# A change to a kernel

A Trainium2 kernel in raw Bass. Each change is traced through the code before it is run; then its result is given, and at the end why.

## The inputs

From the reference program:

~~~python
kernel_name = 'mk_gnn_resnorm_d2_gnn_r8_4d85a6'
~~~

The reference program's inputs, by name, type and shape:

~~~text
x: float32 [6250, 128]
src: int32 [200000]
dst: int32 [200000]
L0_gnn_W: float32 [128, 128]
L0_gnn_att: float32 [1, 4, 64]
L1_gnn_linA_w: float32 [3, 128, 256]
L1_gnn_linA_b: float32 [3, 128]
L1_gnn_linB_w: float32 [3, 1, 128]
L1_gnn_linB_b: float32 [3, 1]
L1_gnn_lin_w: float32 [3, 128, 256]
L1_gnn_lin_b: float32 [3, 128]
L1_gnn_gamma: float32 [2, 128]
L1_gnn_beta: float32 [2, 128]
L1_gnn_final_w: float32 [128, 128]
L1_gnn_final_b: float32 [128]
~~~

## The kernel

This version passes the check below. Parts that the changes do not touch are left out, as marked.

~~~python
from contextlib import ExitStack, contextmanager
import numpy as np
import concourse.bass as bass
from concourse import mybir
F32 = mybir.dt.float32
I32 = mybir.dt.int32
BF16 = mybir.dt.bfloat16
ALU = mybir.AluOpType
ACT = mybir.ActivationFunctionType
P = 128
T = 4
GE = P * T
W = 32
S = 3
H = 4
U = 8
NB = 125
BU = 5
BL = 2 * BU
# ... lines 20 to 24 left out
C_ID, C_A2, C_A1, C_LH, C_LP, C_B, C_AB = (P * n for n in range(7))
C_BB, C_LB, C_GA, C_BE = (P * 7 + n for n in range(4))
PW = P * 7 + 4
# ... lines 28 to 35 left out
def reached(k0, off, n, done=None):
    if done is not None and not done["ahead"]:
        return False
    return not isinstance(k0, int) or k0 + off >= n
def node_steps(eng, turns, order, per=BU):
    def step(turn, off, new=True):
        for lag, stage in order:
            if reached(turn * per, off, lag) and (new or off < lag):
                stage(turn, off - lag)
    for turn in range(2):
        for off in range(per):
            step(turn, off)
    with eng.Fori(2, turns) as turn:
        for off in range(per):
            step(turn, off)
    for off in range(max(lag for lag, stage in order)):
        step(turns, off, new=False)
# ... lines 53 to 55 left out
def gnn_kernel(nc, x, src, dst, W0, att, linA_w, linA_b, linB_w, linB_b, lin_w, lin_b, gamma, beta, final_w, final_b,
               out):
    N, D = x.shape
# ... lines 59 to 67 left out
    NT = N // (NB * BU)
    CT = N // (CH * BU)
    NA = N + W
    TW = 2 * D
    AC = max(NA, N // NB * TW // 2)
# ... lines 73 to 77 left out
    T0 = nc.dram_tensor("gat_rows", (N, TW), F32, kind="Internal").ap()
    SI = nc.dram_tensor("gat_si", (NA * H, 1), F32, kind="Internal").ap()
    T1 = nc.dram_tensor("mp_rows", (N, TW), F32, kind="Internal").ap()
# ... lines 81 to 84 left out
    with ExitStack() as ctx:
# ... lines 86 to 89 left out
        PS = [ctx.enter_context(nc.psum_tensor(f"ps{n}", [P, 512], F32)) for n in range(8)]
        xT = sb("xT", [P, N])
        mh = sb("mh", [P, NA])
        acc = sb("acc", [P, 2, AC])
        hT = mh[:, 0:N]
# ... lines 95 to 114 left out
        G = sb("G", [P, U, T * TW])
# ... lines 116 to 145 left out
        tbl = room(0, TW)
        xblk = room(BU * TW, D)
        atile = room(BL * TW, D)
        hblk = room(BL * TW + BU * D, NB)
        rows_all = acc[:, :, :].rearrange("p s n -> p (s n)")
        a3_all = acc[:, :, :].bitcast(BF16).rearrange("p s n -> p (s n)")
        si_all = weighted[:, :, :].rearrange("p a b -> p (a b)")[:, 0:NT * BU * H]
        yblk = atile[:, :, 0:NB]
        gblk = ring[:, 5:8, :].rearrange("p a b -> p (a b)")[:, 0:BU * 2 * NB].rearrange("p (u s n) -> p u s n", u=BU, s=2)
        xrows = room(0, D)
        x1rows = room(BU * D, D)
# ... lines 157 to 166 left out
        cur = sb("cur", [P, PW])
        wraw = G[:, :, :].rearrange("p u c -> p (u c)")[:, 0:L * 4 * D].rearrange("p (l c) -> p l c", l=L)
        fwraw = G[:, :, :].rearrange("p u c -> p (u c)")[:, L * 4 * D:L * 4 * D + D]
        xall = G[:, :, :].rearrange("p u c -> p (u c)")[:, U * T * TW - NT * BU * D:U * T * TW] \
            .rearrange("p (b c) -> p b c", c=D)
        fwT = sb("fwT", [P, D])
        fbcol = sb("fbcol", [P, 1])
# ... lines 174 to 178 left out
        ident = sb("ident", [P, P])
# ... lines 180 to 246 left out
            return dict(ahead=False, rows=lambda k, off: (x_rows, w * 64 + 64),
                                   window=lambda k, off: (x_win, w * 32 + 32), **sems)
        ln_blk = sem("ln_blk")
        ln_numT = sem("ln_numT")
        ln_den = sem("ln_den")
        ln_rden = sem("ln_rden")
        ln_gat = sem("ln_gat")
        ln_y = sem("ln_y")
        ln_st = sem("ln_st")
        ln_mv = sem("ln_mv")
        ln_sd = sem("ln_sd")
        ln_rs = sem("ln_rs")
        ln_rows = sem("ln_rows")
        ln_x1T = sem("ln_x1T")
        ln_x1 = sem("ln_x1")
        ln_h = sem("ln_h")
        l_cur = sem("l_cur")
        l_blk = sem("l_blk")
        l_kept = sem("l_kept")
        l_ablk = sem("l_ablk")
        l_a_ps = sem("l_a_ps")
        l_ahi = sem("l_ahi")
        l_arem = sem("l_arem")
        l_amid = sem("l_amid")
        l_alo = sem("l_alo")
        l_tab_ps = sem("l_tab_ps")
        l_rows = sem("l_rows")
        l_hrows = sem("l_hrows")
        l_emb_ps = sem("l_emb_ps")
        l_emb = sem("l_emb")
        l_stats = sem("l_stats")
        l_bn = sem("l_bn")
        l_ms = sem("l_ms")
        l_sd = sem("l_sd")
        l_clear = sem("l_clear")
        f_lin = sem("f_lin")
        f_y = sem("f_y")
        f_yT = sem("f_yT")
        f_st = sem("f_st")
        f_mv = sem("f_mv")
        f_sd = sem("f_sd")
        f_rs = sem("f_rs")
        f_nm = sem("f_nm")
        f_out = sem("f_out")
# ... lines 291 to 296 stand in the diff
            return bass.ds(turn * (BU * CH) + off * CH, CH)
        block = ctx.enter_context(nc.Block())
        def windows_before(eng, q):
            eng.wait_ge(x_total, L + 1)
            return eng.value_load(windows[0:1, bass.ds(q, 1)], min_val=0, max_val=MAXW)
        @contextmanager
        def extra_windows(eng, q):
            before = windows_before(eng, q)
            total = windows_before(eng, 1)
            with eng.If(total > 0):
                eng.wait_ge(x_counted, 1)
                eng.sem_inc(waited, 1)
                with eng.Fori(0, NG) as g:
                    count = eng.value_load(more[0:1, bass.ds(g, 1)], min_val=0, max_val=N // W)
                    earlier = eng.value_load(first[0:1, bass.ds(g, 1)], min_val=0, max_val=MAXW)
                    base = eng.value_load(base_sb[0:1, bass.ds(g, 1)], min_val=0, max_val=N - 1)
                    with eng.If(count > 0):
                        with eng.Fori(0, count) as k:
                            yield Window(g=g, node=(base + k * W + W).with_bounds(min_val=W, max_val=N - 1),
                                                  n=earlier + k, w=before + earlier + k, q=q, k=k)
                eng.wait_ge(x_free, before + total + (q + 1))
                eng.sem_inc(waited, 1)
        @block.sync
        def _(sp):
            sp.wait_ge(pads_filled, 2)
            for tile, lst in ((dstI, dst), (srcI, src)):
                sp.dma_start(tile[0:QF, :], lst[0:QF * QW].rearrange("(q e) -> q e", e=QW)).then_inc(edges_loaded, 16)
                sp.dma_start(tile[QF:QF + 1, 0:E - QF * QW],
                             lst[QF * QW:E].rearrange("(q e) -> q e", q=1)).then_inc(edges_loaded, 16)
            def col(ap):
                return ap.rearrange("(p o) -> p o", o=1)
            with nc.allow_non_contiguous_dma(reason="columns of small weights"):
                sp.dma_start(rhs0[:, 0:D], W0).then_inc(weights_loaded, 16)
                for h in range(H):
                    for ij, lo in ((0, C), (1, 0)):
                        sp.dma_start(acol[C * h:C * h + C, ij:ij + 1],
                                     col(att[0, h, lo:lo + C])).then_inc(weights_loaded, 16)
                sp.dma_start(wraw[:, :, 0:2 * D], linA_w.rearrange("l k c -> k l c")).then_inc(weights_loaded, 16)
                sp.dma_start(wraw[:, :, 2 * D:4 * D], lin_w.rearrange("l k c -> k l c")).then_inc(weights_loaded, 16)
                sp.dma_start(fwraw, final_w).then_inc(weights_loaded, 16)
                sp.dma_start(fbcol[:, :], col(final_b)).then_inc(weights_loaded, 16)
                sp.dma_start(params[:, :, C_B:C_B + D],
                             linB_w.rearrange("l o k -> (o l) k").partition_broadcast(P)).then_inc(weights_loaded, 16)
# ... lines 340 to 354 left out
            with sp.Fori(0, NT) as it:
                for u in range(BU):
                    sp.wait_ge(tbl_made, it * (3 * BU) + (3 * u + 3))
                    sp.dma_start(T0[bass.ds(it * (NB * BU) + u * NB, NB), :],
                                 tbl[0:NB, u, 0:TW]).then_inc(tbl_out[u], 16)
# ... lines 360 to 390 left out
            def load_x(turn, off):
# ... lines 392 to 394 left out
                sp.dma_start(xrows[0:NB, u, :],
                             x[nodes(turn, off, BL), :]).then_inc(x_in[u], 16)
            sp.wait_ge(gat["acc"], NG)
            node_steps(sp, NT // 2, ((0, load_x),), BL)
            with sp.Fori(0, L) as l:
                kl = l * NG
                km = kl + windows_before(sp, l)
                with sp.Fori(0, NT // 2) as it:
                    for half in range(2):
                        sp.wait_ge(l_rows, l * (NT * BU) + it * BL + (half * BU + BU))
                        sp.wait_ge(l_hrows, l * (NT * BU) + it * BL + (half * BU + BU))
                        sp.dma_start(T1[bass.ds(it * (NB * BL) + half * NB * BU, NB * BU), :]
                                     .rearrange("(b n) c -> n b c", n=NB),
                                     rows_all[0:NB, row(it, half * BU, TW, 0, BU * TW)]
                                     .rearrange("n (b c) -> n b c", c=TW)).then_inc(tbl_out[half], 16)
                with sp.Fori(0, NT // 2) as it:
                    for half in range(2):
                        sp.wait_ge(l_alo, l * (NT * BU) + it * BL + (half * BU + BU))
                        sp.dma_start(A3[bass.ds(it * (NB * BL) + half * NB * BU, NB * BU), :]
                                     .rearrange("(b n) c -> n b c", n=NB),
                                     a3_all[0:NB, row(it, half * BU, S * D, 0, BU * S * D)]
# ... lines 416 to 448 left out
        def _(pool):
# ... lines 450 to 466 left out
            def gather_extra(table, at):
                pool.wait_ge(x_idx, at.w + 1)
                pool.sem_inc(waited, 1)
                for t in range(T):
                    pool.indirect_dma_start(
                        out=G[:, 0, TW * t:TW * (t + 1)], out_offset=None, in_=table,
# ... lines 473 to 475 left out
            for off in range(U):
                gather(T0, TW, 0, off, 0, None)
            with pool.Fori(1, NG // U) as turn:
                k0 = turn * U
                for off in range(U):
                    gather(T0, TW, k0, off, k0, (gat["R"], k0 + (off - U + 1)))
            with extra_windows(pool, 0) as at:
                gather_extra(T0, at)
            def ln_residual(turn, off):
# ... lines 485 to 487 left out
                nc.gpsimd.tensor_tensor(grows[0:NB, u, :], grows[0:NB, u, :], xrows[0:NB, u, :], ALU.add).then_inc(ln_y, 1)
            node_steps(pool, NT // 2, ((5, ln_residual),), BL)
            with pool.Fori(0, L) as l:
# ... lines 491 to 494 left out
                for off in range(U):
                    gather(T1, TW, 0, off, kl + NG, None)
                with pool.Fori(1, NG // U) as turn:
                    k0 = turn * U
                    for off in range(U):
                        gather(T1, TW, k0, off, kl + k0 + NG, (mp["agg"], km + k0 + (off - U + 1)))
# ... lines 501 to 503 left out
        def _(act):
# ... lines 505 to 507 left out
            for l in range(L):
                act.wait_ge(weightsT_ps, l + 2)
                nc.scalar.copy(params[:, l, C_A2:C_A2 + 4 * D], PS[1 + l][:, :]).then_inc(weightsT_kept, 1)
            def table_xT(turn, off):
# ... lines 512 to 516 left out
                nc.scalar.copy(hblk[:, u, :], PS[u][:, 0:NB]).then_inc(xT_blk, 1)
            def table_save(turn, off):
                act.wait_ge(xT_blk, turn * BU + (off + 1))
                nc.scalar.copy(xT[:, nodes(turn, off)], hblk[:, off % BU, :]).then_inc(xT_saved, 1)
            node_steps(act, NT, ((1, table_xT), (2, table_save)))
            def copy_idx(k0, off):
                nc.scalar.copy(idx[:, T * (off % U):T * (off % U) + T],
# ... lines 524 to 533 left out
            def gat_den4(k0, off, done=gat):
# ... lines 535 to 537 left out
                nc.scalar.copy(den4[:, off % 2, :], PS[6 + off % 2][0:H, 0:W]).then_inc(done["den4"], 1)
# ... lines 539 to 542 left out
                    act.wait_ge(done["den"], k0 + (off - 1))
                    act.wait_ge(done["R"], k0 + (off - 1))
                act.wait_ge(done["al"][3], k0 + (off + 1))
                nc.scalar.activation(ex[:, off % 2, :].rearrange("p (s c) -> p s c", c=C),
                                     al[:, off % 2, 3, :].unsqueeze(2).to_broadcast([P, T * H, C]),
                                     ACT.Exp).then_inc(done["ex"], 1)
            def idx_slot_past(k0, off, before):
                act.wait_ge(gathered[(off + LOOKAHEAD) % U], before + 64 * ((off + LOOKAHEAD) // U))
            def gat_step(k0, off, new=True):
                if new:
                    if reached(k0, off, U - LOOKAHEAD):
                        idx_slot_past(k0, off, 8 * k0)
                    copy_idx(k0, off + LOOKAHEAD)
                    gat_pen(k0, off)
                if reached(k0, off, 2) and (new or off < 2):
                    gat_exp(k0, off - 2)
                if reached(k0, off, 3):
                    gat_den4(k0, off - 3)
            for off in range(U):
                gat_step(0, off)
            with act.Fori(1, NG // U) as turn:
                k0 = turn * U
                for off in range(U):
                    gat_step(k0, off)
            for off in range(3):
                gat_step(NG, off, new=False)
            def copy_idx_extra(at):
                act.wait_ge(x_free, at.w + (at.q + 1))
                nc.scalar.copy(xidx[:, :], idx_all[:, bass.ds(at.g * T, T)]).then_inc(x_idx, 1)
            with extra_windows(act, 0) as at:
                copy_idx_extra(at)
                for stage in (gat_pen, gat_exp, gat_den4):
                    stage(NG + at.n, 0, one_by_one(gat_sems, at.w))
            def ln_block(turn, off):
                n = turn * BL
                if reached(n, off, BU):
                    act.wait_ge(ln_numT, n + (off - BU + 1))
                nc.scalar.copy(gblk[:, off % BU, :, :], acc[:, :, nodes(turn, off, BL)]).then_inc(ln_blk, 1)
            def ln_sqrt(turn, off):
                n, u = turn * BL, off % BU
                if reached(n, off, BU):
                    act.wait_ge(ln_rs, n + (off - BU + 1))
                act.wait_ge(ln_mv, n + (off + 1))
# ... lines 586 to 594 stand in the diff
                kl = l * NG
                km = kl + windows_before(act, l)
                act.wait_ge(l_cur, l + 1)
                act.sem_inc(waited, 1)
                lb = l * (NT * BU)
                def keep(turn, off):
                    act.wait_ge(l_blk, turn * BL + lb + (off + 1))
                    nc.scalar.copy(hT[:, nodes(turn, off, BL)], hblk[:, off % BU, :]).then_inc(l_kept, 1)
                def h_rows(turn, off):
# ... lines 604 to 610 stand in the diff
                for off in range(U - LOOKAHEAD):
                    idx_ahead(0, off)
                def a_high(turn, off):
                    act.wait_ge(l_a_ps, turn * BL + lb + (off + 1))
                    nc.scalar.copy(a3_all[0:NB, row(turn, off, S * D, 0)], PS[off % BU][0:NB, 0:D]).then_inc(l_ahi, 1)
                def a_middle(turn, off):
                    act.wait_ge(l_arem, turn * BL + lb + (off + 1))
                    nc.scalar.copy(a3_all[0:NB, row(turn, off, S * D, D)], atile[0:NB, off % BU, :]).then_inc(l_amid, 1)
                for half in range(2):
                    act.wait_ge(tbl_out[half], l * (8 * NT) + 24 * NT)
                act.sem_inc(waited, 1)
                node_steps(act, NT // 2, ((2, a_high), (4, a_middle)), BL)
                def gate_of(k0, off, done=mp):
                    act.wait_ge(done["logit"], km + k0 + (off + 1))
                    nc.scalar.activation(gate[:, off % 4, :], logit[:, off % 4, :], ACT.Sigmoid,
                                         bias=cur[:, C_BB:C_BB + 1]).then_inc(done["gate"], 1)
                def step(k0, off, new=True):
                    if reached(k0, off, U - LOOKAHEAD) and new:
                        idx_ahead(k0, off)
                    if reached(k0, off, 1):
                        gate_of(k0, off - 1)
                for off in range(U):
                    step(0, off)
                with act.Fori(1, NG // U) as turn:
                    k0 = turn * U
                    for off in range(U):
                        step(k0, off)
                step(NG, 0, new=False)
                with extra_windows(act, l + 1) as at:
                    copy_idx_extra(at)
                    gate_of(NG + at.n, 0, one_by_one(mp_sems, at.w))
                def relu(turn, off):
                    act.wait_ge(l_emb_ps, turn * BU + l * (CT * BU) + (off + 1))
                    nc.scalar.activation(hT[:, chunk(turn, off)], PS[off % BU][:, 0:CH], ACT.Relu,
                                         bias=cur[:, C_LB:C_LB + 1]).then_inc(l_emb, 1)
                node_steps(act, CT, ((1, relu),))
                act.wait_ge(l_bn, l * 4 + 2)
                nc.scalar.activation(mv[:, 2:3], mv[:, 1:2], ACT.Sqrt, bias=epsc[:, 0:1]).then_inc(l_sd, 1)
            def f_scale(turn, off):
                n, u = turn * BL, off % BU
                if reached(n, off, BU):
                    act.wait_ge(out_done[u], turn * 32 + 16 * (off // BU))
                act.wait_ge(f_nm, n + (off + 1))
# ... lines 654 to 661 left out
            node_steps(act, NT // 2, ((6, f_scale), (4, f_sqrt)), BL)
        @block.vector
        def _(dve):
# ... lines 665 to 682 left out
            then(v.tensor_scalar(ident[:, :], iotaF[:, 0:P], pF[:, 0:1], None, ALU.is_equal))
# ... lines 684 to 721 left out
            then(v.tensor_copy(fwT[:, :], PS[0][:, D:2 * D]))
            assert done[0] == PREP_WT
            for l in range(L):
                then(v.tensor_copy(params[:, l, C_ID:C_ID + P], ident[:, :]))
# ... lines 726 to 733 left out
            def table_x(turn, off):
# ... lines 735 to 737 left out
                v.tensor_single_scalar(xblk[0:NB, u, :].unsqueeze(1), xall[0:NB, bass.ds(n + off, 1), :], 0.0,
                                       ALU.add).then_inc(x_blk, 1)
            def table_rows(turn, off):
# ... lines 741 to 744 left out
                v.tensor_single_scalar(tbl[0:NB, u, 0:D], PS[u][0:NB, P:P + D], 0.0, ALU.add).then_inc(tbl_made, 1)
                v.tensor_single_scalar(tbl[0:NB, u, D:2 * D].rearrange("n (w h) -> n w h", h=H),
                                       PS[u][0:NB, P + D:P + D + H].unsqueeze(1).to_broadcast([NB, W, H]), 0.0,
                                       ALU.add).then_inc(tbl_made, 1)
                v.tensor_single_scalar(si_all[0:NB, bass.ds(n * H + off * H, H)], PS[u][0:NB, P + D + H:P + D + 2 * H], 0.0,
                                       ALU.add).then_inc(tbl_made, 1)
            for u in range(BU):
                dve.wait_ge(x_in[u], 16)
            node_steps(dve, NT, ((0, table_x), (3, table_rows)))
# ... lines 754 to 756 left out
            v.tensor_reduce(shift[32:33, :], R[32:33, 0, 0:NG], mybir.AxisListType.X, ALU.add).then_inc(more_copied, 1)
# ... lines 758 to 786 left out
            def gat_mx(k0, off, done=gat):
# ... lines 788 to 795 left out
                v.tensor_tensor_reduce(junk[:, :], PS[off % 2][:, :], pen[:, off % 2, :], 1.0, -BIG, ALU.add, ALU.max,
                                       m[:, 0:1]).then_inc(done["mx"], 1)
            def gat_mxs(k0, off, done=gat):
                m, w = mx[:, off % 4, :], off % 4
                dve.wait_ge(done["mx"], k0 + (off + 1))
                v.tensor_tensor(m[:, 1:2], m[:, 0:1], sm[:, w, 0, 0:1], ALU.add).then_inc(done["mxs"], 1)
# ... lines 802 to 830 left out
            def gat_e8s(k0, off, done=gat):
# ... lines 832 to 834 left out
                v.tensor_reduce(e8[:, off % 2, :, :],
                                PS[2 + off % 2][:, 0:T * S * 2 * H].rearrange("p (t s c) -> p t c s", t=T, s=S),
                                mybir.AxisListType.X, ALU.add).then_inc(done["e8s"], 1)
            def views(off):
                return e8[:, off % 2, :, :], al[:, off % 2, :, :].rearrange("p s (t h) -> p s t h", t=T)
            def gat_al0(k0, off, done=gat):
# ... lines 841 to 844 left out
                v.tensor_tensor(a[:, 0, :, :], e[:, :, 0:H], Grows[:, off % U, :, D:D + H],
                                ALU.add).then_inc(done["al"][0], 1)
# ... lines 847 to 893 left out
            def gat_acc(k0, off, done=gat):
                t2 = tt[:, off % 2, :, :].rearrange("p a (s n) -> p a s n", s=2)
                dve.wait_ge(done["tt"], 2 * k0 + (2 * off + 2))
                v.tensor_tensor(held["run"], t2[:, 0, :, :], t2[:, 1, :, :], ALU.add).then_inc(done["acc"], 1)
# ... lines 898 to 937 left out
            with dve.If(total > 0):
# ... lines 939 to 942 left out
                while d < NG:
                    added(v.tensor_copy(sums[1 - n][:, 0:d], sums[n][:, 0:d]))
                    added(v.tensor_tensor(sums[1 - n][:, d:NG], sums[n][:, d:NG], sums[n][:, 0:NG - d], ALU.add))
# ... lines 946 to 961 left out
            def ln_dens(turn, off):
# ... lines 963 to 966 left out
                v.tensor_single_scalar(dens[0:NB, u, 0, :], PS[u][0:NB, P:P + H], 1e-16, ALU.add).then_inc(ln_den, 1)
# ... lines 968 to 983 left out
                dve.wait_ge(ln_y, n + (off + 1))
                if reached(n, off, BU):
                    dve.wait_ge(ln_mv, n + (off - BU + 1))
                v.bn_stats(bst[0:NB, u, :], grows[0:NB, u, :]).then_inc(ln_st, 1)
            def ln_mean_var(turn, off):
                n, u = turn * BL, off % BU
                dve.wait_ge(ln_st, n + (off + 1))
                if reached(n, off, BU):
                    dve.wait_ge(ln_rows, n + (off - BU + 1))
                dve.sem_inc(waited, 1)
                v.bn_aggr(bmv[0:NB, u, :], bst[0:NB, u, :]).then_inc(ln_mv, 1)
            def ln_deviation(turn, off):
                n, u = turn * BL, off % BU
                dve.wait_ge(ln_sd, n + (off + 1))
                if reached(n, off, BU):
                    dve.wait_ge(ln_rows, n + (off - BU + 1))
                v.reciprocal(brs[0:NB, u, :], bsd[0:NB, u, :]).then_inc(ln_rs, 1)
            def ln_scale(turn, off):
                n, u = turn * BL, off % BU
                dve.wait_ge(ln_rs, n + (off + 1))
                if reached(n, off, BU):
                    dve.wait_ge(ln_x1T, n + (off - BU + 1))
                v.tensor_scalar(x1rows[0:NB, u, :], grows[0:NB, u, :], bmv[0:NB, u, 0:1], brs[0:NB, u, :],
                                ALU.subtract, ALU.mult).then_inc(ln_rows, 1)
            node_steps(dve, NT // 2, ((8, ln_deviation), (6, ln_stats), (9, ln_scale), (2, ln_dens), (7, ln_mean_var),
                                      (3, ln_recip), (4, ln_divide)), BL)
            dve.wait_ge(ln_x1, NT * BU)
            dve.wait_ge(ln_h, NT * BU)
            dve.sem_inc(l_bn, 1)
            with dve.Fori(0, L) as l:
                kl = l * NG
                km = kl + windows_before(dve, l)
                dve.wait_ge(l_bn, l * 4 + 1)
                v.tensor_copy(cur[:, :], params[:, bass.ds(l, 1), :].rearrange("p o c -> p (o c)")).then_inc(l_cur, 1)
                dve.wait_ge(l_cur, l + 1)
                dve.sem_inc(waited, 1)
                lb = l * (NT * BU)
                def normed(turn, off):
                    n = turn * BL + lb
                    if reached(turn * BL, off, BU):
                        dve.wait_ge(l_tab_ps, n + (off - BU + 1))
                        dve.wait_ge(l_kept, n + (off - BU + 1))
                    v.tensor_scalar(hblk[:, off % BU, :], hT[:, nodes(turn, off, BL)], bn[:, 0:1], bn[:, 1:2], ALU.mult,
                                    ALU.add).then_inc(l_blk, 1)
# ... lines 1028 to 1036 stand in the diff
                        dve.wait_ge(l_a_ps, n + (off - BU + 1))
                    v.tensor_single_scalar(hblk[:, off % BU, :], hT[:, nodes(turn, off, BL)], 0.0,
                                           ALU.add).then_inc(l_ablk, 1)
                def a_rest(turn, off):
                    n, u = turn * BL + lb, off % BU
                    if reached(turn * BL, off, BU):
                        dve.wait_ge(l_alo, n + (off - BU + 1))
                    dve.wait_ge(l_ahi, n + (off + 1))
                    v.tensor_tensor(atile[0:NB, u, :], PS[u][0:NB, 0:D], a3_all[0:NB, row(turn, off, S * D, 0)],
                                    ALU.subtract).then_inc(l_arem, 1)
                def a_low(turn, off):
                    dve.wait_ge(l_amid, turn * BL + lb + (off + 1))
                    v.tensor_tensor(a3_all[0:NB, row(turn, off, S * D, 2 * D)], atile[0:NB, off % BU, :],
                                    a3_all[0:NB, row(turn, off, S * D, D)], ALU.subtract).then_inc(l_alo, 1)
                dve.wait_ge(l_tab_ps, lb + NT * BU)
                dve.wait_ge(l_kept, lb + NT * BU)
                dve.sem_inc(waited, 1)
                node_steps(dve, NT // 2, ((5, a_low), (0, again), (3, a_rest)), BL)
                for half in range(2):
                    dve.wait_ge(a_out[half], l * (8 * NT) + 8 * NT)
                dve.sem_inc(waited, 1)
                v.memset(acc[:, 0, 0:NA], 0.0).then_inc(l_clear, 1)
                def mp_selT(k0, off, done=mp):
                    if reached(k0, off, 4, done):
                        dve.wait_ge(done["hk"], km + k0 + (off - 3))
                    dve.wait_ge(*done["window"](kl + k0, off))
                    make_selT(k0, off, selT16, S * W, pF[0:S * W, 5:6], done["selT"])
                def mp_sel(k0, off, done=mp):
                    make_sel(k0, off, done["sel"])
                def mp_hidden(k0, off, done=mp):
                    dve.wait_ge(*done["rows"](kl + k0, off))
                    if reached(k0, off, 2, done):
                        dve.wait_ge(done["logit"], km + k0 + (off - 1))
                    dve.wait_ge(done["hk"], km + k0 + (off + 1))
                    v.tensor_tensor(pen[:, off % 2, :].rearrange("p (t c) -> p t c", t=T),
                                    PS[off % 2][:, :].rearrange("p (t c) -> p t c", t=T),
                                    Grows[:, off % U, :, D:2 * D], ALU.add).then_inc(done["hidden"], 1)
                def mp_logit(k0, off, done=mp):
                    if reached(k0, off, 1, done):
                        dve.wait_ge(done["logit"], km + k0 + off)
                    if reached(k0, off, 4, done):
                        dve.wait_ge(done["gate"], km + k0 + (off - 3))
                    dve.wait_ge(done["hidden"], km + k0 + (off + 1))
                    for t in range(T):
                        v.scalar_tensor_tensor(junk[:, P * t:P * t + P], pen[:, off % 2, P * t:P * t + P], 0.0,
                                               cur[:, C_B:C_B + D], ALU.max, ALU.mult,
# ... lines 1083 to 1090 left out
                def mp_E(k0, off, done=mp):
# ... lines 1092 to 1095 left out
                    v.tensor_tensor(run, run, PS[2 + off % 2][:, 0:W], ALU.add).then_inc(done["acc"], 1)
# ... lines 1097 to 1099 left out
                        if reached(k0, off, lag) and (new or off < lag):
                            stage(k0, off - lag)
                load_bases(0, 0, U)
                dve.wait_ge(l_clear, l + 1)
                for off in range(U):
                    step(0, off)
                with dve.Fori(1, NG // U) as turn:
                    k0 = turn * U
                    load_bases(k0, -U, U)
                    for off in range(U):
                        step(k0, off)
                load_bases(NG, -U, 0)
                for off in range(4):
                    step(NG, off, new=False)
                dve.wait_ge(mp["acc"], km + NG)
                dve.sem_inc(x_free, 1)
                with extra_windows(dve, l + 1) as at:
                    now, k0 = one_by_one(mp_sems, at.w), NG + at.n
                    dve.wait_ge(x_free, at.w + (at.q + 1))
                    base[0] = at.node
                    make_extra_sel(at, selT16, S * W, pF[0:S * W, 5:6], now["selT"], now["sel"], now["window"](0, 0))
                    for stage in (mp_hidden, mp_logit, mp_C, mp_E):
                        stage(k0, 0, now)
                    dve.wait_ge(now["acc"], km + k0 + 1)
                    dve.sem_inc(x_free, 1)
                def emb_stats(turn, off):
                    dve.wait_ge(l_emb, turn * BU + l * (CT * BU) + (off + 1))
                    v.bn_stats(stats[:, bass.ds(turn * BU + off, 1), :].rearrange("p o s -> p (o s)"),
                               hT[:, chunk(turn, off)]).then_inc(l_stats, 1)
                node_steps(dve, CT, ((2, emb_stats),))
                dve.wait_ge(l_stats, l * (CT * BU) + CT * BU)
                dve.sem_inc(waited, 1)
                v.bn_aggr(mv[:, 0:2], stats[:, :, :].rearrange("p n s -> p (n s)")).then_inc(l_bn, 1)
                dve.wait_ge(l_sd, l + 1)
                v.reciprocal(mv[:, 3:4], mv[:, 2:3]).then_inc(l_bn, 1)
                dve.wait_ge(l_bn, l * 4 + 3)
                v.tensor_tensor(bn[:, 0:1], mv[:, 3:4], cur[:, C_GA:C_GA + 1], ALU.mult).then_inc(l_bn, 1)
                dve.wait_ge(l_bn, l * 4 + 4)
                v.tensor_tensor(mv[:, 2:3], mv[:, 0:1], bn[:, 0:1], ALU.mult).then_inc(l_ms, 1)
                dve.wait_ge(l_ms, l + 1)
                v.tensor_tensor(bn[:, 1:2], cur[:, C_BE:C_BE + 1], mv[:, 2:3], ALU.subtract).then_inc(l_bn, 1)
            def f_residual(turn, off):
                n, u = turn * BL, off % BU
# ... lines 1143 to 1149 stand in the diff
                dve.wait_ge(f_yT, turn * BL + (off + 1))
                v.bn_stats(bst[0:NB, u, :], PS[u][0:NB, 0:D]).then_inc(f_st, 1)
            def f_mean_var(turn, off):
                u = off % BU
                dve.wait_ge(f_st, turn * BL + (off + 1))
                dve.sem_inc(waited, 1)
                v.bn_aggr(bmv[0:NB, u, :], bst[0:NB, u, :]).then_inc(f_mv, 1)
            def f_deviation(turn, off):
                n, u = turn * BL, off % BU
                if reached(n, off, BU):
                    dve.wait_ge(f_out, n + (off - BU + 1))
                dve.wait_ge(f_sd, n + (off + 1))
                v.reciprocal(brs[0:NB, u, :], bsd[0:NB, u, :]).then_inc(f_rs, 1)
            def f_shift(turn, off):
                u = off % BU
                dve.wait_ge(f_rs, turn * BL + (off + 1))
                v.scalar_tensor_tensor(bnm[0:NB, u, :], bmv[0:NB, u, 0:1], -1.0, brs[0:NB, u, :], ALU.mult,
                                       ALU.mult).then_inc(f_nm, 1)
            node_steps(dve, NT // 2, ((6, f_shift), (1, f_residual), (3, f_stats), (5, f_deviation), (4, f_mean_var)), BL)
        @block.tensor
        def _(pe):
            mm, tr = nc.tensor.matmul, nc.tensor.transpose
            pe.wait_ge(prep, PREP_IDENT)
            pe.wait_ge(weights_loaded, 16 * NW)
            tr(PS[0][:, 0:D], rhs0[:, 0:D], ident[:, :])
            tr(PS[0][:, D:2 * D], fwraw, ident[:, :]).then_inc(weightsT_ps, 1)
            for l in range(L):
                for n, c in enumerate((D, 0, 2 * D, 3 * D)):
                    i = tr(PS[1 + l][:, n * D:n * D + D], wraw[:, l, c:c + D], ident[:, :])
                i.then_inc(weightsT_ps, 1)
            for n, lst in enumerate((relF, srcF)):
                pe.wait_ge(prep, (PREP_REL, PREP_SRC)[n])
                for t in range(T):
                    if n:
                        pe.wait_ge(prep, PREP_SRC + t + 1)
                    for c in range(CQ):
                        i = tr(PS[4 + t][:, P * c:P * c + QP],
                               lst[:, GE * c:GE * c + GE].rearrange("q (p t) -> q p t", t=T)[:, :, t],
                               ident[0:QP, 0:QP])
                    i.then_inc(edgesT_ps, 1)
            pe.wait_ge(prep, PREP_WT)
            mm(PS[0][:, 2 * D:2 * D + 2 * H], WT[:, :], ablk[:, :], start=True, stop=True).then_inc(wa_ps, 1)
            pe.wait_ge(prep, PREP_WA)
            pe.wait_ge(weightsT_kept, L)
            def table_turn(turn, off):
# ... lines 1195 to 1198 left out
                tr(PS[u][:, 0:NB], xblk[0:NB, u, :], ident[0:NB, 0:NB]).then_inc(xT_ps, 1)
            def table_gat(turn, off):
                n, u = turn * BU, off % BU
                pe.wait_ge(xT_blk, n + (off + 1))
                mm(PS[u][0:NB, P:P + D + 2 * H], hblk[:, u, :], rhs0[:, :], start=True, stop=True).then_inc(t0_ps, 1)
            node_steps(pe, NT, ((1, table_turn), (2, table_gat)))
            def gat_sjT(k0, off, done=gat):
# ... lines 1206 to 1208 left out
                for t in range(T):
                    i = tr(PS[off % 2][:, P * t:P * t + P], Grows[:, off % U, t, D:2 * D], ident[:, :])
                i.then_inc(done["sjT"], 1)
            def gat_e8(k0, off, done=gat):
# ... lines 1213 to 1218 left out
                for t in range(T):
                    mm(PS[2 + b][:, S * 2 * H * t:S * 2 * H * t + S * 2 * H], selT16[:, off % 4, P * t:P * t + P],
                       rhs16[:, b, :, :].rearrange("p s c -> p (s c)"), start=True, stop=True)
                pe.wait_ge(done["dg"], k0 + (off + 1))
                for s in range(S):
                    i = mm(PS[2 + b][:, P:P + W], headrep[:, :], dg[:, b, s, :], start=(s == 0), stop=(s == S - 1))
                i.then_inc(done["e8"], 1)
            def gat_den(k0, off, done=gat):
                b = off % 2
                if reached(k0, off, 2, done):
                    pe.wait_ge(done["den4"], k0 + (off - 1))
                pe.wait_ge(done["sel"], k0 + (off + 1))
                pe.wait_ge(done["ex"], k0 + (off + 1))
                for t in range(T):
                    i = mm(PS[6 + b][0:H, 0:W], ex[:, b, D * t:D * t + D:C], sel[:, off % U, W * t:W * t + W],
                           start=(t == 0), stop=(t == T - 1))
                i.then_inc(done["den"], 1)
            def gat_nd(k0, off, done=gat):
                b = off % 2
                if reached(k0, off, 2, done):
                    pe.wait_ge(done["tt"], 2 * k0 + (2 * off - 2))
                pe.wait_ge(done["den4"], k0 + (off + 1))
                mm(PS[4 + b][:, W:2 * W], rep4[:, :], den4[:, b, :], start=True, stop=True)
                pe.wait_ge(done["R"], k0 + (off + 1))
                for t in range(T):
                    i = mm(PS[4 + b][:, 0:W], R[:, b, D * t:D * t + D], sel[:, off % U, W * t:W * t + W],
                           start=(t == 0), stop=(t == T - 1))
                i.then_inc(done["nd"], 1)
            def gat_step(k0, off, new=True):
                if new:
                    gat_sjT(k0, off)
                for lag, stage in ((3, gat_den), (4, gat_nd), (1, gat_e8)):
                    if reached(k0, off, lag) and (new or off < lag):
                        stage(k0, off - lag)
            for off in range(U):
                gat_step(0, off)
            with pe.Fori(1, NG // U) as turn:
                k0 = turn * U
                for off in range(U):
                    gat_step(k0, off)
            for off in range(4):
                gat_step(NG, off, new=False)
            with extra_windows(pe, 0) as at:
                for stage in (gat_sjT, gat_e8, gat_den, gat_nd):
                    stage(NG + at.n, 0, one_by_one(gat_sems, at.w))
            def ln_turn(turn, off):
                n, u = turn * BL, off % BU
                if reached(n, off, BU):
                    pe.wait_ge(ln_gat, n + (off - BU + 1))
                pe.wait_ge(ln_blk, n + (off + 1))
                tr(PS[u][0:NB, 0:D], gblk[:, u, 0, :], ident[:, :])
# ... lines 1270 to 1280 stand in the diff
                km = kl + windows_before(pe, l)
                pe.wait_ge(l_cur, l + 1)
                pe.sem_inc(waited, 1)
                lb = l * (NT * BU)
                def table(turn, off):
# ... lines 1286 to 1295 stand in the diff
                    n, u = turn * BL + lb, off % BU
                    if reached(turn * BL, off, BU):
                        pe.wait_ge(l_arem, n + (off - BU + 1))
                    pe.wait_ge(l_ablk, n + (off + 1))
                    mm(PS[u][0:NB, 0:D], hblk[:, u, :], cur[:, C_A1:C_A1 + D], start=True, stop=True).then_inc(l_a_ps, 1)
                pe.wait_ge(l_hrows, lb + NT * BU)
                pe.sem_inc(waited, 1)
                node_steps(pe, NT // 2, ((1, table_a),), BL)
                def mp_hk(k0, off, done=mp):
                    if reached(k0, off, 2, done):
                        pe.wait_ge(done["hidden"], km + k0 + (off - 1))
                    pe.wait_ge(*done["window"](kl + k0, off))
                    pe.wait_ge(done["selT"], km + k0 + (off + 1))
                    for t in range(T):
                        i = mm(PS[off % 2][:, D * t:D * t + D], selT16[0:S * W, off % 4, P * t:P * t + P],
                               awin[:, off % 4, :], start=True, stop=True)
                    i.then_inc(done["hk"], 1)
                def mp_agg(k0, off, done=mp):
                    if reached(k0, off, 2, done):
                        pe.wait_ge(done["acc"], km + k0 + (off - 1))
                    pe.wait_ge(done["selw"], km + k0 + (off + 1))
                    for t in range(T):
                        i = mm(PS[2 + off % 2][:, 0:W], Grows[:, off % U, t, 0:D], selw[:, off % 4, W * t:W * t + W],
                               start=(t == 0), stop=(t == T - 1))
                    i.then_inc(done["agg"], 1)
                def step(k0, off, new=True):
                    if reached(k0, off, 3) and (new or off < 3):
                        mp_agg(k0, off - 3)
                    if new:
                        mp_hk(k0, off)
                for off in range(U):
                    step(0, off)
                with pe.Fori(1, NG // U) as turn:
                    k0 = turn * U
                    for off in range(U):
                        step(k0, off)
                for off in range(3):
                    step(NG, off, new=False)
                with extra_windows(pe, l + 1) as at:
                    for stage in (mp_hk, mp_agg):
                        stage(NG + at.n, 0, one_by_one(mp_sems, at.w))
                pe.wait_ge(mp["acc"], km + NG)
                pe.sem_inc(waited, 1)
                def emb(turn, off):
                    n, c = turn * BU + l * (CT * BU), chunk(turn, off)
                    if reached(turn * BU, off, BU):
                        pe.wait_ge(l_emb, n + (off - BU + 1))
                    mm(PS[off % BU][:, 0:CH], cur[:, C_LH:C_LH + D], hT[:, c], start=True, stop=False)
                    mm(PS[off % BU][:, 0:CH], cur[:, C_LP:C_LP + D], acc[:, 0, c], start=False,
# ... lines 1345 to 1354 stand in the diff
                    pe.wait_ge(f_out, n + (off - BU + 1))
                pe.wait_ge(f_y, n + (off + 1))
                tr(PS[u][0:NB, 0:D], yblk[:, u, :], ident[:, :]).then_inc(f_yT, 1)
            pe.wait_ge(l_emb, L * CT * BU)
            node_steps(pe, NT // 2, ((0, f_linear), (2, f_turn)), BL)
_INS = ["x", "src", "dst", "L0_gnn_W", "L0_gnn_att", "L1_gnn_linA_w", "L1_gnn_linA_b", "L1_gnn_linB_w",
        "L1_gnn_linB_b", "L1_gnn_lin_w", "L1_gnn_lin_b", "L1_gnn_gamma", "L1_gnn_beta", "L1_gnn_final_w",
        "L1_gnn_final_b"]
def kernel(**inputs):
    import concourse.bacc as bacc
    from concourse.bass_utils import run_bass_kernel_spmd
    nc = bacc.Bacc("TRN2", target_bir_lowering=False, num_devices=1)
    arrays, args = {}, []
    for name in _INS:
        a = np.ascontiguousarray(inputs[name])
        arrays[f"in_{name}"] = a
        args.append(nc.dram_tensor(f"in_{name}", a.shape, mybir.dt.from_np(a.dtype), kind="ExternalInput").ap())
    shape = arrays["in_x"].shape
    args.append(nc.dram_tensor("out_0", shape, F32, kind="ExternalOutput").ap())
    gnn_kernel(nc, *args)
    r = run_bass_kernel_spmd(nc, [arrays], core_ids=[0])
    return r.results[0]["out_0"]
~~~

## The check

Each version is built for the chip and then run in the instruction-level simulator with its race detector on. The run must end, and the outputs must be finite and agree with the reference within bounds. A version can fail by a data race, a semaphore race, a deadlock, NaN or inf, wrong values, a read of memory that it has not written, or a refusal by the build. The simulator fills memory that was never written with NaN and refuses most reads of bytes that still belong to an earlier tile.

## Change 1, to the kernel above

~~~diff
--- before.py
+++ after.py
@@ -291,6 +291,10 @@
         out_done = [sem(f"out_done{n}") for n in range(BU)]
         def nodes(turn, off, per=BU):
             return bass.ds(turn * (per * NB) + off * NB, NB)
+        def spare(off):
+            return BU + off % BU % (8 - BU)
+        def spare_since(off):
+            return next(n for n in range(1, BU + 1) if spare(off - n) == spare(off))
         def row(turn, off, width, lo, n=D):
             return bass.ds(turn * (BL * width) + (off * width + lo), n)
         def chunk(turn, off):
@@ -586,9 +590,9 @@
                 nc.scalar.activation(bsd[0:NB, u, :], bmv[0:NB, u, 1:2], ACT.Sqrt, bias=epsc[0:NB, 0:1]).then_inc(ln_sd, 1)
             def ln_to_x1(turn, off):
                 act.wait_ge(ln_x1T, turn * BL + (off + 1))
-                nc.scalar.copy(xT[:, nodes(turn, off, BL)], PS[5 + off % 2][:, 0:NB]).then_inc(ln_x1, 1)
+                nc.scalar.copy(xT[:, nodes(turn, off, BL)], PS[spare(off)][:, 0:NB]).then_inc(ln_x1, 1)
             def ln_to_h(turn, off):
-                nc.scalar.copy(hT[:, nodes(turn, off, BL)], PS[5 + off % 2][:, 0:NB]).then_inc(ln_h, 1)
+                nc.scalar.copy(hT[:, nodes(turn, off, BL)], PS[spare(off)][:, 0:NB]).then_inc(ln_h, 1)
             act.wait_ge(gat["acc"], NG)
             node_steps(act, NT // 2, ((0, ln_block), (7, ln_sqrt), (10, ln_to_x1), (10, ln_to_h)), BL)
             with act.Fori(0, L) as l:
@@ -604,7 +608,7 @@
                     n, u = turn * BL + lb, off % BU
                     act.wait_ge(l_tab_ps, n + (off + 1))
                     nc.scalar.copy(rows_all[0:NB, row(turn, off, TW, 0)], PS[u][0:NB, 0:D]).then_inc(l_hrows, 1)
-                node_steps(act, NT // 2, ((2, h_rows), (1, keep)), BL)
+                node_steps(act, NT // 2, ((3, h_rows), (1, keep)), BL)
                 def idx_ahead(k0, off):
                     idx_slot_past(k0, off, 8 * kl + 8 * k0 + 8 * NG)
                     copy_idx(k0, off + LOOKAHEAD)
@@ -1028,9 +1032,9 @@
                 def c_rows(turn, off):
                     n = turn * BL + lb
                     dve.wait_ge(l_tab_ps, n + (off + 1))
-                    v.tensor_tensor(rows_all[0:NB, row(turn, off, TW, D)], PS[5 + off % 2][0:NB, 0:D],
+                    v.tensor_tensor(rows_all[0:NB, row(turn, off, TW, D)], PS[spare(off)][0:NB, 0:D],
                                     cur[0:NB, C_AB:C_AB + D], ALU.add).then_inc(l_rows, 1)
-                node_steps(dve, NT // 2, ((2, c_rows), (0, normed)), BL)
+                node_steps(dve, NT // 2, ((3, c_rows), (0, normed)), BL)
                 def again(turn, off):
                     n = turn * BL + lb
                     if reached(turn * BL, off, BU):
@@ -1143,7 +1147,7 @@
                 if reached(n, off, BU):
                     dve.wait_ge(f_yT, n + (off - BU + 1))
                 dve.wait_ge(f_lin, n + (off + 1))
-                v.scalar_tensor_tensor(yblk[:, u, :], PS[5 + off % 2][:, 0:NB], fbcol[:, 0:1], xT[:, nodes(turn, off, BL)], ALU.add,
+                v.scalar_tensor_tensor(yblk[:, u, :], PS[spare(off)][:, 0:NB], fbcol[:, 0:1], xT[:, nodes(turn, off, BL)], ALU.add,
                                        ALU.add).then_inc(f_y, 1)
             def f_stats(turn, off):
                 u = off % BU
@@ -1270,11 +1274,12 @@
                 mm(PS[u][0:NB, P:P + H], gblk[:, u, 1, :], dsel[:, :], start=True, stop=True).then_inc(ln_numT, 1)
             def ln_back(turn, off):
                 n, u = turn * BL, off % BU
-                if reached(n, off, 2):
-                    pe.wait_ge(ln_x1, n + (off - 1))
-                    pe.wait_ge(ln_h, n + (off - 1))
+                since = spare_since(off)
+                if reached(n, off, since):
+                    pe.wait_ge(ln_x1, n + (off - since + 1))
+                    pe.wait_ge(ln_h, n + (off - since + 1))
                 pe.wait_ge(ln_rows, n + (off + 1))
-                tr(PS[5 + off % 2][:, 0:NB], x1rows[0:NB, u, :], ident[0:NB, 0:NB]).then_inc(ln_x1T, 1)
+                tr(PS[spare(off)][:, 0:NB], x1rows[0:NB, u, :], ident[0:NB, 0:NB]).then_inc(ln_x1T, 1)
             node_steps(pe, NT // 2, ((9, ln_back), (1, ln_turn)), BL)
             with pe.Fori(0, L) as l:
                 kl = l * NG
@@ -1286,10 +1291,11 @@
                     n, u = turn * BL + lb, off % BU
                     if reached(turn * BL, off, BU):
                         pe.wait_ge(l_hrows, n + (off - BU + 1))
-                    if reached(turn * BL, off, 2):
-                        pe.wait_ge(l_rows, n + (off - 1))
+                    since = spare_since(off)
+                    if reached(turn * BL, off, since):
+                        pe.wait_ge(l_rows, n + (off - since + 1))
                     pe.wait_ge(l_blk, n + (off + 1))
-                    mm(PS[5 + off % 2][0:NB, 0:D], hblk[:, u, :], cur[:, C_A2:C_A2 + D], start=True, stop=True)
+                    mm(PS[spare(off)][0:NB, 0:D], hblk[:, u, :], cur[:, C_A2:C_A2 + D], start=True, stop=True)
                     tr(PS[u][0:NB, 0:D], hblk[:, u, :], ident[:, :]).then_inc(l_tab_ps, 1)
                 node_steps(pe, NT // 2, ((1, table),), BL)
                 def table_a(turn, off):
@@ -1345,10 +1351,10 @@
                        stop=True).then_inc(l_emb_ps, 1)
                 node_steps(pe, CT, ((0, emb),))
             def f_linear(turn, off):
-                n, b = turn * BL, 5 + off % 2
-                if reached(n, off, 2):
-                    pe.wait_ge(f_y, n + (off - 1))
-                mm(PS[b][:, 0:NB], fwT[:, :], hT[:, nodes(turn, off, BL)], start=True, stop=True).then_inc(f_lin, 1)
+                n, since = turn * BL, spare_since(off)
+                if reached(n, off, since):
+                    pe.wait_ge(f_y, n + (off - since + 1))
+                mm(PS[spare(off)][:, 0:NB], fwT[:, :], hT[:, nodes(turn, off, BL)], start=True, stop=True).then_inc(f_lin, 1)
             def f_turn(turn, off):
                 n, u = turn * BL, off % BU
                 if reached(n, off, BU):
~~~

### Trace

1. The hunks, in the diff's order.
   - Helpers `spare(off)` and `spare_since(off)` are added in the kernel's scope.
   - ACT `ln_to_x1`, `ln_to_h`: the bank read moves from `PS[5 + off % 2]` to `PS[spare(off)]`.
   - ACT layer loop: `h_rows` goes from lag 2 to lag 3.
   - DVE `c_rows`: new bank read, and lag 2 to lag 3.
   - DVE `f_residual`: new bank read.
   - PE `ln_back`: new bank written; waits on `ln_x1`/`ln_h` go back `since` blocks.
   - PE `table`: new bank for the matmul; the `l_rows` wait goes back `since`.
   - PE `f_linear`: new bank; the `f_y` wait goes back `since`.

2. Values of the helpers. BU = 5, so `BU + off % BU % (8 - BU)` is 5 + (off % 5) % 3. For off 0..4 the banks are 5, 6, 7, 5, 6, and 5..9 repeat them. The highest bank is 7, and `PS` has 8 tensors. `spare_since`: off 0 tests -1 (residue 4, bank 6), then -2 (residue 3, bank 5), giving 2. Off 1: 0 is bank 5, -1 is bank 6, giving 2. Off 2: 6, 5, 6, 5, then -3 (residue 2, bank 7), giving 5. Off 3: 7, 6, 5, giving 3. Off 4: 5, 7, 6, giving 3. `next` always finds a match because n = 5 has the same residue.

3. Does the pattern stay aligned over turns and negative offsets? All three users run with `per` = BL = 10, a multiple of 5. PE calls `ln_back(turn, off - 9)` and ACT calls `ln_to_x1(turn, off - 10)`. Block 12 is off 2 of turn 1 or off -8 of turn 2; -8 % 5 = 2, so both give bank 7. Writer and reader agree for every block.

4. Are the PE waits strong enough? For block k they ask for count k - since + 1, hence completion of block k - since, the previous user of that bank. By hand in `ln_back`: k = 0, 1, 2 have no wait (0 < 2, 1 < 2, 2 < 5). k = 3 gives value 1, so block 0, bank 5. k = 4 gives 2, so block 1, bank 6. k = 5 (since 2) gives 4, block 3, bank 5. k = 6 gives 5, block 4, bank 6. k = 7 (since 5) gives 3, block 2, bank 7. In turn 1 at off -7, k = 3 and the value is 10 - 7 - 3 + 1 = 1, the same. With a runtime turn `reached` returns True, and turn is at least 2 there, so every value is positive. Both readers are covered, since `ln_x1` and `ln_h` are both waited on.

5. Could the relaxed waits remove an order that something else used? For `table`, since 5 drops the `l_rows` guard from block k-2 to k-5. `hblk[u]` is guarded by `normed` waiting on `l_tab_ps` and `l_kept`; `PS[u]` by `l_hrows`; SP waits on `l_rows` itself. For `f_linear`, `yblk` reuse waits on `f_yT`, and `PS[u]` on `f_out`. That wait also orders `bst` and `bmv` reuse: `f_st` of k follows `f_yT` of k, which follows `f_out` of k-5. In the ln phase `x1rows` reuse waits on `ln_x1T`. None of these runs through the altered waits. Some ln guards (lines 968 to 983) are left out.

6. Bank 7 is new to these phases; who touched it before? In the gat phase PE writes `PS[6 + b]` in `gat_den`, and ACT reads it in `gat_den4`. PE's `gat_nd` has `pe.wait_ge(done["den4"], k0 + (off + 1))` for every block, the last one NG - 1 included, and likewise for extra windows. PE therefore has seen the final bank-7 read before its first `ln_back` write there. Earlier `PS[4 + t]` transposes in preparation are older still. `ln_turn` uses banks 0 to 4, so block-numbered banks do not meet bank 7.

7. From ln to layer 0: `table` block 2 writes bank 7 with no wait, while the last ACT reads of bank 7 are `ln_to_x1`/`ln_to_h` near the end. DVE has `dve.wait_ge(ln_x1, NT * BU)` and `dve.wait_ge(ln_h, NT * BU)`, then `sem_inc(l_bn, 1)`, the copy to `cur`, and `l_cur`; PE has `pe.wait_ge(l_cur, l + 1)`. Every ACT read is finished by then.

8. From layer 0 to layer 1, and to the final stage: the last readers of the spare banks are `c_rows` on DVE. SP waits for `l_rows` before the T1 store, `tbl_out` counts that store, and ACT waits for `tbl_out[half]` before `a_high`. `l_ahi` feeds `a_rest`, whose `l_arem` feeds `table_a` on PE. This chain ends long before the next `table` or `f_linear`. Banks 5 to 7 are unused by mp, whose PSUM tiles are `PS[off % 2]` and `PS[2 + off % 2]`, and by `emb` (banks 0 to 4).

9. Lag 3: can the three queues block one another? At step s, DVE does `c_rows(s-3)` then `normed(s)`; ACT `h_rows(s-3)` then `keep(s-1)`; PE `table(s-1)`. `c_rows(s-3)` needs `table(s-3)`, which needs `normed(s-3)` (done), `c_rows` of s-5 or older (done at DVE step s-2 or earlier) and `h_rows(s-8)` (ACT step s-5). `normed(s)` needs `table(s-5)` and `keep(s-5)`; the latter sits in ACT step s-4 behind `h_rows(s-7)`, which needs `table(s-7)`. Every edge leads to an earlier step, or to an older block in the same step. With s = 5: `c_rows(2)`, then `normed(5)` wants `table(0)` and `keep(0)`; ACT step 1 gives `keep(0)`. No cycle appears.

10. Does the drain complete the counts? The tail is `range(max(lag))` = 3. DVE runs `c_rows` at offs -3, -2, -1; ACT runs `h_rows` at the same three and `keep(-1)` once, at off 0. Totals stay NT * BU per layer, so `pe.wait_ge(l_hrows, lb + NT * BU)` and SP's `l_rows` waits are met. `row(turn, -3, TW, 0)` with turn at least 1 is turn*10*TW - 3*TW, positive and equal to the block's own columns.

11. Are late `h_rows` reads safe? `PS[u]` is rewritten by `table(k+5)`, which waits for `l_hrows` of k. `table_a` rewrites those banks only after the full `l_hrows`. Bank 5 for `c_rows` of block 3 is rewritten by block 5, which waits for count 5 - 2 + 1 = 4, so block 3 is read. The Trainium skill's PSUM page says that two engines on one bank and quadrant at once raise a collision; these waits separate the PE write from the read.

12. `f_linear`: k = 2 writes bank 7 unguarded, covered by step 8. k = 7 waits for `f_y` ≥ 3, so block 2 was read. Its wait cannot hang: DVE's `f_residual` lags 1 and needs `f_lin` only for its own block, plus `f_yT` of k-5; PE's `f_turn` of k-5 is issued well before `f_linear(k)`.

13. Operands and names: the matmuls still write PSUM, within one bank (125 or 128 fp32 columns); DVE operations keep one PSUM tensor input; ACT reads PSUM legally. `spare` is defined before the block and uses Python ints only. No `5 + off % 2` reader or writer in the printed ln, table and final stages is left unmatched.

14. Weighing: no fault was found. The riskiest new access is PE's first write to bank 7 in `ln_back` block 2 after gat's use of that bank, closed by the `den4` wait in `gat_nd`. Next is the uneven reuse distance, closed by `n + (off - since + 1)`. What remains is the left-out lines. The forecast is a pass.

Verdict before the run: it passes the check (chance of passing: 95 in 100).

### Result

The version passed the check.

## Why change 1 passed

A near version failed with a data race:

~~~text
PsumBankConflict: PSUM bank conflict (core 0): PE WRITE(ps5) and the earlier Activation READ(ps5) both use PSUM bank 5, partitions 0-31, and nothing orders them: the earlier instruction is Activation instruction #2101 and engine PE is only synchronized with Activation instructions through #2099.
Prior Instruction I-3055 : ACT TensorCopy out=[dt.float32@mh_set+375:[[6282, 128], [1, 125]]] in=[dt.float32@ps5_set+256:[[512, 128], [1, 125]]]  update:S[ln_h]++1
[cut]
~~~

From that version to this one (the hunks that bear on the fault; 4 others are left out):

~~~diff
--- before.py
+++ after.py
@@ -293,6 +293,7 @@
             return bass.ds(turn * (per * NB) + off * NB, NB)
         def spare(off):
-            s = off % BU
-            return PS[BU + s % (8 - BU)][:, s // (8 - BU) * 2 * P:s // (8 - BU) * 2 * P + P]
+            return BU + off % BU % (8 - BU)
+        def spare_since(off):
+            return next(n for n in range(1, BU + 1) if spare(off - n) == spare(off))
         def row(turn, off, width, lo, n=D):
             return bass.ds(turn * (BL * width) + (off * width + lo), n)
@@ -590,7 +591,7 @@
             def ln_to_x1(turn, off):
                 act.wait_ge(ln_x1T, turn * BL + (off + 1))
-                nc.scalar.copy(xT[:, nodes(turn, off, BL)], spare(off)[:, 0:NB]).then_inc(ln_x1, 1)
+                nc.scalar.copy(xT[:, nodes(turn, off, BL)], PS[spare(off)][:, 0:NB]).then_inc(ln_x1, 1)
             def ln_to_h(turn, off):
-                nc.scalar.copy(hT[:, nodes(turn, off, BL)], spare(off)[:, 0:NB]).then_inc(ln_h, 1)
+                nc.scalar.copy(hT[:, nodes(turn, off, BL)], PS[spare(off)][:, 0:NB]).then_inc(ln_h, 1)
             act.wait_ge(gat["acc"], NG)
             node_steps(act, NT // 2, ((0, ln_block), (7, ln_sqrt), (10, ln_to_x1), (10, ln_to_h)), BL)
@@ -1274,9 +1275,10 @@
             def ln_back(turn, off):
                 n, u = turn * BL, off % BU
-                if reached(n, off, BU):
-                    pe.wait_ge(ln_x1, n + (off - BU + 1))
-                    pe.wait_ge(ln_h, n + (off - BU + 1))
+                since = spare_since(off)
+                if reached(n, off, since):
+                    pe.wait_ge(ln_x1, n + (off - since + 1))
+                    pe.wait_ge(ln_h, n + (off - since + 1))
                 pe.wait_ge(ln_rows, n + (off + 1))
-                tr(spare(off)[:, 0:NB], x1rows[0:NB, u, :], ident[0:NB, 0:NB]).then_inc(ln_x1T, 1)
+                tr(PS[spare(off)][:, 0:NB], x1rows[0:NB, u, :], ident[0:NB, 0:NB]).then_inc(ln_x1T, 1)
             node_steps(pe, NT // 2, ((9, ln_back), (1, ln_turn)), BL)
             with pe.Fori(0, L) as l:
~~~

Five block slots share three banks: `return BU + off % BU % (8 - BU)` gives 5, 6, 7, 5, 6. The easiest break is to wait for the wrong earlier block. `since = spare_since(off)` finds the last block in the same bank, at distances 2, 2, 5, 3, 3. In `ln_back`, block 5 therefore waits for `ln_x1` and `ln_h` at 5 - 2 + 1 = 4, so block 3 has been read.

The near version put slots 3 and 4 at column 256 of banks 5 and 6, but waited BU blocks back. Block 5 asked only for count 1, block 0. The message names an ACT copy with `ps5_set+256` in, `mh_set+375` out and `S[ln_h]++1`. 375 = 3 * 125, so this is `ln_to_h` of block 3. The PE write is likely block 5's transpose, at column 0 of bank 5; the message does not print its block.

Disjoint columns do not help. The rule is in the message ("both use PSUM bank 5, partitions 0-31, and nothing orders them"), and the Trainium skill's page "PSUM — Partial Sum Buffer" also guards by bank and quadrant, not by address. The same `since` wait stands in `table` on `l_rows` and in `f_linear` on `f_y`. The near version's faults there are likely but not run.

On a chip. No chip run of this version is shown, and a pass in the simulator leaves that open.

The trace in hindsight. Step 4 decided it, on the distances from step 2: block 5 waits for 4, block 4 for 2, block 7 for 3, and all recount correctly. Step 11 repeats the count for `table`. The pass settles, for the simulator, the new use of bank 7 in step 6, the lag of 3 in step 9 and the reuse across layers in step 8. Step 5 rested partly on ln guards that are left out, and said so. Step 8's claim about the mp phase rests on the printed stages; `mp_C` is left out.

To carry over. When rotating blocks share PSUM banks unevenly, work out for each slot which block last used that bank, whatever its columns, and check that the writer waits for that block's readers.
